# Graph attention layer with edge features, batch normalisation and final normalisation

A Trainium2 kernel in Tile, and a series of changes to it. Each change is traced through the code, then its result is given.

Edges come in tiles of 128; windows of up to four tiles are paired into groups, and a software-pipelined loop over the groups loads edge data, projects queries, forms scores on VectorE, takes clipped exponentials on ScalarE and sums messages per node with one-hot matmuls on TensorE. Key and value rows are read from the DRAM table `kvd`, mostly by indirect gathers on the GpSimd queue. For the groups in `row_plan`, the eighth tile is instead fetched row by row on the SP and Activation queues into a `byrow` tile, and each of its 128 DMAs adds 16 to a semaphore of `rows_in` on which VectorE waits in `rows_there`. All other order comes from Tile, which tracks dependencies, takes the extra edges that `pace` adds and hands out the slots of each tag. A tail finishes the last two groups, the batch statistics and the output stage, with `any_order` as the path taken when a flag is set.

## The inputs

The reference program's inputs, by name, type and shape:

~~~text
x: float32 [12500, 128]
src: int32 [212500]
dst: int32 [212500]
edge_attr_128: float32 [212500, 128]
L0_gnn_WQ: float32 [128, 128]
L0_gnn_WK: float32 [128, 128]
L0_gnn_WV: float32 [128, 128]
L0_gnn_WE: float32 [128, 128]
L0_gnn_bn_gamma: float32 [128]
L0_gnn_bn_beta: float32 [128]
~~~

## The kernel

This version passes the check below. Parts that the changes do not touch are left out, as marked.

~~~python
from contextlib import ExitStack
import concourse.bass as bass
import concourse.tile as tile
from concourse import mybir
from concourse.bass import ds
from concourse._compat import with_exitstack
F32 = mybir.dt.float32
BF16 = mybir.dt.bfloat16
U8 = mybir.dt.uint8
I32 = mybir.dt.int32
AF = mybir.ActivationFunctionType
OP = mybir.AluOpType
AX = mybir.AxisListType
ET = mybir.EngineType
P = 128
H = 8
DH = 16
W = P + H
G = 8
U = 4
WN = 64
CH = 512
NSLOT = 8
NX = 8
EARLY = 3
RUN = 64
ROWS = P
FIRST_ROW = 8
ROW_LAG = 3
SP_ROWS = 20
ACT_ROWS = 12
RQ = 4
NSEM = 6
LAST = [3, 2]
def plan(N, T):
    n, r = divmod(T - sum(LAST), U)
    sizes = [U] * n + [r] * (r > 0) + list(LAST)
    assert n > 1 and len(sizes) % 2 == 0
    starts = [sum(sizes[:g]) for g in range(len(sizes))]
    cuts = list(range(0, N - 64, CH)) + [N - 64, N]
    due = {}
    thr = [0.0] * len(sizes)
    for j, c in enumerate(cuts[1:]):
        need = (c + (64 if c < N - CH else 24)) * T
        g = next((g for g, t in enumerate(starts) if t * N >= need), None)
        if g is not None:
            due.setdefault(g, []).append(j)
            thr[g] = float(c)
    return sizes, starts, cuts, due, thr
def row_plan(sizes):
    full = sizes.count(U) // 2
    groups, end = [], P
    while FIRST_ROW + -(-end // (SP_ROWS + ACT_ROWS)) - 1 + ROW_LAG < full:
        groups.append(FIRST_ROW + -(-end // (SP_ROWS + ACT_ROWS)) - 1 + ROW_LAG)
        end += P
    return groups
def row_groups(sizes):
    return [2 * g for g in row_plan(sizes)]
@with_exitstack
def gnn_kernel(
    ctx: ExitStack,
    tc: tile.TileContext,
    x: bass.AP,
    xT: bass.AP,
    src: bass.AP,
    rsrc: bass.AP,
    dst: bass.AP,
    dstb: bass.AP,
    eaT: bass.AP,
    wq: bass.AP,
    wk: bass.AP,
    wv: bass.AP,
    we: bass.AP,
    gamma: bass.AP,
    beta: bass.AP,
    thr: bass.AP,
    out: bass.AP,
    slow_only: bool = False,
):
    nc = tc.nc
    N, D = out.shape
    T = src.shape[1]
    NW = dstb.shape[1]
    usizes, ustarts, cuts, due, _ = plan(N, T)
    NG = NW // 2
    sizes = [usizes[2 * g] + usizes[2 * g + 1] for g in range(NG)]
    starts = [ustarts[2 * g] for g in range(NG)]
    NCH = len(cuts) - 1
    assert D == P and NW == len(usizes)
    ctx.enter_context(tc.manual_schedule())
    consts = ctx.enter_context(tc.tile_pool(name="consts", bufs=1))
    dram = ctx.enter_context(tc.tile_pool(name="dram", bufs=1, space=bass.MemoryType.DRAM))
    rows = ctx.enter_context(tc.tile_pool(name="rows", bufs=1))
    lps = ExitStack()
    pps = ExitStack()
    psp = pps.enter_context(tc.tile_pool(name="psum", bufs=1, space=bass.MemoryType.PSUM))
    wp = lps.enter_context(tc.tile_pool(name="work", bufs=2))
    tps = ExitStack()
    tab = tps.enter_context(tc.tile_pool(name="table", bufs=1))
    late = []
    kvd = dram.tile([N, 2 * P], F32, name="kvd")
    at_half, half_rows = [], [0, 0]
    for w, k in enumerate(usizes):
        at_half.append(half_rows[w % 2])
        half_rows[w % 2] += k
    relT = [dram.tile([n, P], BF16, name=f"relT{h}") for h, n in enumerate(half_rows)]
    small_ps = psp.tile([P, 4, P], F32, name="ps_m", bufs=1)
    sum_ps = psp.tile([P, 4 * P], F32, name="ps_a", bufs=1)
    iota_ps, spare_ps = small_ps[:, 2, :], sum_ps[:, W:W + P]
    def exp_ps(g):
        c = (g % 2) * G * H
        return small_ps[:, 3, c:c + G * H].rearrange("p (t h) -> p t h", h=H)
    nxg = min(NX, sum(k == G for k in sizes))
    srcs = consts.tile([P, T], I32, name="srcs")
    nc.scalar.dma_start(srcs[:, :nxg * G], src[:, :nxg * G])
    w_kv = consts.tile([P, 2 * P], F32, name="w_kv")
    nc.sync.dma_start(w_kv[:, :P], wk)
    nc.sync.dma_start(w_kv[:, P:], wv)
    hx = consts.tile([P, N + P], F32, name="hx")
    cut = RUN * U
    loaded = [0]
    def load_xT(upto):
        while loaded[0] < min(upto, N):
            c = loaded[0]
            n = min(512 if c < 1024 else 1024, N - c)
            nc.sync.dma_start(hx[:, c:c + n], xT[:, c:c + n])
            loaded[0] += n
    load_xT(1024)
    base_i = consts.tile([P, NW], I32, name="base_i")
    rel_i = consts.tile([P, T], I32, name="rel_i")
    rel = rel_i.bitcast(F32)
    w_q = consts.tile([P, P], F32, name="w_q")
    w_e = consts.tile([P, P], F32, name="w_e")
    gb = consts.tile([P, 2], F32, name="gb")
    def load_rest():
        nc.scalar.dma_start(base_i, bass.AP(tensor=dstb.tensor, offset=dstb.offset, ap=[[0, P], [1, NW]]))
        nc.scalar.dma_start(rel_i[:, :cut], dst[:, :cut])
        for q, m, c, n, at in row_loads:
            nc.scalar.dma_start(row_ids[q % P:q % P + m, c:c + n], bass.AP(
                tensor=rsrc.tensor, offset=rsrc.offset + at, ap=[[n, m], [1, n]]))
        nc.scalar.dma_start(w_q, wq)
        nc.scalar.dma_start(w_e, we)
        nc.scalar.dma_start(srcs[:, nxg * G:cut], src[:, nxg * G:cut])
    def load_last():
        nc.scalar.dma_start(rel_i[:, cut:], dst[:, cut:])
        nc.scalar.dma_start(srcs[:, cut:], src[:, cut:])
        nc.scalar.dma_start(gb[:, 0:1], gamma)
        nc.scalar.dma_start(gb[:, 1:2], beta)
    io_i = wp.tile([P, 4, P], I32, name="xt", bufs=2)[:, 0, :]
    nc.gpsimd.iota(io_i, pattern=[[1, P]], base=0, channel_multiplier=0)
    pi_i = consts.tile([P, 1], I32, name="pi_i")
    nc.gpsimd.iota(pi_i, pattern=[[0, 1]], base=0, channel_multiplier=1)
    nc.vector.tensor_copy(iota_ps, io_i)
    piota = consts.tile([P, 1], F32, name="piota")
    nc.vector.tensor_copy(piota, pi_i)
    ident = consts.tile([P, P], F32, name="ident")
    nc.vector.tensor_scalar(ident, iota_ps, piota, None, op0=OP.is_equal)
    wiota = consts.tile([P, 1], F32, name="wiota")
    nc.vector.tensor_copy(wiota[:WN], piota[:WN])
    nc.vector.tensor_scalar(wiota[WN:], piota[WN:], float(-WN), None, op0=OP.add)
    cent = consts.tile([P, P], F32, name="cent")
    nc.vector.tensor_scalar(cent, ident, -1.0 / P, None, op0=OP.add)
    ones = consts.tile([P, 1], F32, name="ones")
    nc.vector.memset(ones, 1.0)
    ones_row = consts.tile([1, P], F32, name="ones_row")
    nc.vector.memset(ones_row, 1.0)
    eps = consts.tile([P, 1], F32, name="eps")
    nc.vector.memset(eps, 1e-5)
    nc.vector.memset(hx[:, N:], 0.0)
    stats = consts.tile([P, NCH, 6], F32, name="stats")
    KV, XG, SLOT, PAIR = {}, {}, {}, {}
# ... lines 172 to 175 left out
    def slot(i):
        return rows.tile([P, 2 * G * P], F32, name=f"slot{i}")
    first = slot(NSLOT).rearrange("p (h c d) -> p h c d", h=2, d=2 * P)
    def table_tile(q):
        return first[:, q % 4] if q % 4 < 2 else tab.tile([P, 4, 2 * P], F32, name="t", bufs=2)
    def kv_view(g, t):
        SLOT[g] = t[0]
        v = t[1].rearrange("p (g d) -> p g d", d=2 * P)
        KV[g] = lambda a, b, c, n=P: (v[:, a:b, c:c + n] if g not in by_row or b < G else
                                      by_row[g][:, :, c:c + n])
    def gather(out, table, e):
        return nc.gpsimd.indirect_dma_start(out=out, out_offset=None, in_=table,
                                            in_offset=bass.IndirectOffsetOnAxis(ap=srcs[:, e:e + 1], axis=0))
    queued = []
    def issue(n=0):
        while len(queued) > n:
            f, *a = queued.pop(0)
            f(*a)
    def pace(step):
        if queued:
            f, *a = queued.pop(0)
            tc.add_manual_dep(f(*a).ins, step.ins.name,
                              mybir.DependencyInfo(mybir.DependencyClass.Sync, mybir.DependencyReason.DATA),
                              reason="pace")
    by_row, fill = {}, {}
    row_loads = []
    n = SP_ROWS + ACT_ROWS
    row_tiles = row_plan(usizes)
    tot = len(row_tiles) * P
    for q in range(-(-tot // n)):
        fill[FIRST_ROW + q] = (q % P, q // P * n, q * n)
    for q in range(0, tot // n, P):
        row_loads.append((q, min(P, tot // n - q), q // P * n, n, q * n))
    if tot % n:
        q = tot // n
        row_loads.append((q, 1, q // P * n, tot % n, q * n))
    cols = -(-tot // (P * n)) * n
    by_row.update({g: None for g in row_tiles})
    rows_in = [tc.alloc_semaphore(f"rows_in{i}") for i in range(NSEM)]
    row_ids = consts.tile([P, cols], I32, name="row_ids")
    nc.vector.memset(row_ids, 0)
    kvb = kvd.bitcast(U8).rearrange("n d -> (n d)")
    def parts(g, a, b):
        return [(a, b - 1), (b - 1, b)] if g in by_row and b == G else [(a, b)]
    def fetch_rows(g, et, a, b):
        if g not in fill:
            return
        p, c, at = fill[g]
        b = min(b, tot - at)
        if b <= a:
            return
        eng = {ET.SP: nc.sync, ET.Activation: nc.scalar}[et]
        _, offs = nc.values_load_multi_w_load_instructions(
            row_ids[p:p + 1, c + a:c + b], engines=(et,), min_val=0, max_val=(N - 1) * 8 * P,
            skip_runtime_bounds_check_because="node ids")
        for r, off in enumerate(offs, at + a):
            k = row_tiles[r // P]
            if r % P == 0:
                by_row[k] = late[0].tile([P, 1, 2 * P], F32, name="byrow", bufs=3)
            d = eng.dma_start(by_row[k][r % P:r % P + 1, 0, :].bitcast(U8), kvb[ds(off, 8 * P)].unsqueeze(0))
            d.then_inc(rows_in[r // P % NSEM], 16)
            tc.no_tile_sem_insts.add(d.ins.name)
            tc.add_to_no_dep_group(f"rows{k}", d.ins)
    def rows_there(g):
        k = row_tiles.index(g)
        w = nc.vector.wait_ge(rows_in[k % NSEM], 16 * P * (k // NSEM + 1))
        tc.declare_fence(w.ins, group=f"rows{g}")
    def own(g, a, b, step):
        if g in by_row and b == G and b - a == 1:
            tc.declare_no_dep(step.ins, group=f"rows{g}", reason="the semaphore of the rows")
    def load_kv():
        while free and pending and table[0]:
            g = pending.pop(0)
            i = free.pop(0)
            kv_view(g, (i, slot(i)))
            for j in range(sizes[g] - (g in by_row)):
                queued.append((gather, KV[g](j, j + 1, 0, 2 * P).rearrange("p a d -> p (a d)"), kvd,
                               starts[g] + j))
            if not steady[0]:
                issue()
    for g in range(nxg):
# ... lines 257 to 260 left out
        for j in range(G):
            queued.append((gather, XG[g][:, j, :], x, g * G + j))
    for _ in range(11):
        f, *a = queued.pop(0)
        f(*a)
    turn = [0]
    def evac(o, i, act=None):
        turn[0] += 1
        if act or (act is None and turn[0] % 2):
            return nc.scalar.activation(o, i, AF.Copy)
        return nc.vector.tensor_copy(o, i)
    def wide():
        t = psp.tile([P, 4, P], F32, name=("ps_e", "ps_q")[turn[0] % 2], bufs=2)
        return t.rearrange("p (a b) d -> p a (b d)", b=2)
    def turned():
        return psp.tile([P, 4, P], F32, name="ps_t", bufs=2)
    XT = {}
    def turn_x(g, a, act=None):
        XT[g, a] = wp.tile([P, 4, P], F32, name="xt", bufs=2)
        ps = turned()
        for j in range(4):
            nc.tensor.transpose(ps[:, j, :], XG[g][:, a + j, :], ident)
        evac(XT[g, a], ps, act)
    def project(g, a, ps_kv, act=None):
        for c in (0, 2):
            ps = ps_kv()
            for j in (0, 1):
                nc.tensor.matmul(ps[:, j, :], XT[g, a][:, c + j, :], w_kv, start=True, stop=True)
            evac(KV[g](a + c, a + c + 2, 0, 2 * P), ps, act)
        if a and (g % 2 or g == nxg - 1):
            free.append(PAIR[g // 2])
            load_kv()
    def within(f, g):
        return f(g) if 0 <= g < NG else None
    runs = []
    for w, k in enumerate(usizes):
        if runs and runs[-1][2] == k and runs[-1][1] - runs[-1][0] < RUN:
            runs[-1][1] = w + 1
        else:
            runs.append([w, w + 1, k])
    def vw(a, r):
        return a[:, ustarts[r[0]]:ustarts[r[0]] + (r[1] - r[0]) * r[2]].rearrange("p (g k) -> p g k", k=r[2])
    def bc(a, r):
        return a[:, r[0]:r[1], None].to_broadcast([P, r[1] - r[0], r[2]])
    base_f = consts.tile([P, NW], F32, name="base_f")
    lim = consts.tile([P, NW], F32, name="lim")
    keep = consts.tile([P, NG], F32, name="keep")
    carry = consts.tile([P, NG], F32, name="carry")
    def locate():
        nc.vector.tensor_copy(base_f, base_i)
        nc.vector.tensor_sub(lim[:, :NW - 1], base_f[:, 1:], base_f[:, :NW - 1])
        nc.vector.memset(lim[:, NW - 1:], float(P))
        of = lim.rearrange("p (g h) -> p g h", h=2)
        for h in (0, 1):
            r = slice(h * WN, (h + 1) * WN)
            nc.vector.tensor_scalar(keep[r], of[r, :, h], wiota[r], None, op0=OP.is_gt)
            nc.vector.tensor_scalar(carry[r], of[r, :, h], wiota[r], None, op0=OP.is_equal)
        nc.vector.tensor_scalar(lim, lim, WN - 0.5, None, op0=OP.min)
    def place(r):
        nc.vector.tensor_copy(vw(rel, r), vw(rel_i, r))
        nc.vector.tensor_tensor(vw(rel, r), vw(rel, r), bc(base_f, r), op=OP.subtract)
        k = r[2]
        for w in range(r[0], r[1], P // (2 * k) * 2):
            z = min(w + P // (2 * k) * 2, r[1])
            stage = wp.tile([P, 4, P], F32, name="xt", bufs=2)[:, 0, :]
            spans, n = [], 0
            for v in range(w, min(w + 2, z)):
                c = len(range(v, z, 2))
                nc.vector.tensor_copy(stage[:, n:n + c * k].rearrange("p (g k) -> p g k", k=k),
                                      vw(rel, r)[:, v - r[0]:z - r[0]:2, :])
                spans.append((v, n, c * k))
                n += c * k
            ps = spare_ps
            nc.tensor.transpose(ps[:n], stage[:, :n], ident)
            row = wp.tile([P, P], BF16, name="relrow", bufs=2)
            nc.vector.tensor_copy(row[:n], ps[:n])
            for v, a, m in spans:
                nc.scalar.dma_start(relT[v % 2][at_half[v]:at_half[v] + m, :], row[a:a + m])
    RB = {}
    def load_quad(q):
        t = late[0].tile([P, RQ, U * P], BF16, name="rbq", bufs=2)
        for h in (0, 1):
            nc.sync.dma_start(t[h * WN:(h + 1) * WN].rearrange("p k d -> p (k d)"), bass.AP(
                tensor=relT[h].tensor, offset=relT[h].offset + at_half[2 * RQ * q + h] * P,
                ap=[[0, WN], [1, RQ * U * P]]))
        for k in range(RQ):
            RB[RQ * q + k] = t[:, k, :]
    quads = range(-(-2 * FIRST_ROW // RQ), sizes.count(G) // RQ)
    def load_rel(g):
        if g // RQ in quads:
            return
        RB[g] = wp.tile([P, U * P], BF16, name="rb", bufs=2)
        for h in (0, 1):
            n = usizes[2 * g + h]
            nc.sync.dma_start(RB[g][h * WN:(h + 1) * WN, :n * P], bass.AP(
                tensor=relT[h].tensor, offset=relT[h].offset + at_half[2 * g + h] * P, ap=[[0, WN], [1, n * P]]))
    mv = consts.tile([P, 2], F32, name="mv")
    ab = consts.tile([P, 2], F32, name="ab")
    flat = stats.rearrange("p c k -> p (c k)")
    NPRE = NCH - 3
    pre = consts.tile([P, 3], F32, name="pre")
    nc.vector.memset(pre[:, 0:1], 1.0)
    npre = consts.tile([P, 3], F32, name="npre")
    nc.vector.memset(npre, float(cuts[NPRE]))
    nc.vector.memset(npre[:, 1:2], 1.0)
    def norm_first():
        nc.vector.bn_aggr(pre[:, 1:3], stats[:, :NPRE, :])
        nc.vector.tensor_tensor(stats[:, NPRE - 1, 3:6], pre, npre, op=OP.mult)
    def norm_scale(at=0):
        nc.vector.bn_aggr(mv, flat[:, at:])
        nc.scalar.activation(ab[:, 0:1], mv[:, 1:2], AF.Sqrt, bias=eps)
        nc.vector.reciprocal(ab[:, 0:1], ab[:, 0:1])
        nc.vector.tensor_mul(ab[:, 0:1], ab[:, 0:1], gb[:, 0:1])
    def norm_shift():
        nc.vector.tensor_mul(ab[:, 1:2], ab[:, 0:1], mv[:, 0:1])
        nc.vector.tensor_sub(ab[:, 1:2], gb[:, 1:2], ab[:, 1:2])
    warm = consts.tile([P, 1], F32, name="warm")
    bad = consts.tile([P, len(runs) + 1], F32, name="bad")
    bad_i = consts.tile([1, 1], I32, name="bad_i")
    def check(i):
        if i < len(runs):
            tmp = wp.tile([P, 4, P], F32, name="xt", bufs=2).rearrange("p a b -> p (a b)")[:, :RUN * U] \
# ... lines 383 to 388 left out
        elif i == len(runs):
            t, thr_s = (wp.tile([P, 4, P], F32, name="xt", bufs=2).rearrange("p a b -> p (a b)")[0:1, :NW]
# ... lines 391 to 396 left out
        elif i == len(runs) + 1:
            t = wp.tile([P, 1], F32, name="bad1", bufs=1)
# ... lines 399 to 405 left out
    NY = -(-N // B4)
    XR = {}
    todo = list(range(NY))
    def width(i):
        return min(B4, N - i * B4)
    def load_x():
        t = slot(free.pop(0))
        for k in range(4):
            if todo:
                i = todo.pop(0)
                XR[i] = t[:, k * B4:(k + 1) * B4]
                nc.sync.dma_start(XR[i][:, :width(i)], xT[:, i * B4:i * B4 + width(i)])
    EA, OH, OT, Q3, XW, BASE, MSG, QE, OS, AT, AGG, WT, PW = ({} for _ in range(13))
    def nt(g):
        return sizes[g]
    def halves(g):
        return [(0, usizes[2 * g]), (usizes[2 * g], nt(g))]
    def load(g):
        n = nt(g)
        EA[g] = wp.tile([P, G, P], F32, name="ea", bufs=3)
        nc.sync.dma_start(EA[g][:, :n, :].rearrange("p a b -> p (a b)"),
                          eaT[:, starts[g] * P:(starts[g] + n) * P])
    def project_main(g):
        half = [table_tile(2 * (g % 2) + a) for a in (0, 1)]
        KV[g] = lambda a, b, c, n=P: half[a // 4][:, a % 4:a % 4 + b - a, c:c + n]
        turn_x(g, 0, True)
        turn_x(g, 4, True)
        yield
        for a in (0, 4):
            project(g, a, lambda: turned().rearrange("p (a b) d -> p a (b d)", b=2), True)
            yield
    def q_window(g):
        _, BASE[g] = nc.values_load_multi_w_load_instructions(
            base_i[0:1, 2 * g:2 * g + 2], engines=(ET.Activation,), min_val=0, max_val=N,
            skip_runtime_bounds_check_because="node ids")
        XW[g] = wp.tile([P, P], F32, name="xw", bufs=8)
        for h in (0, 1):
            nc.scalar.activation(XW[g][:, h * WN:(h + 1) * WN], hx[:, ds(BASE[g][h], WN)], AF.Copy)
    def onehot(g):
        n, m = usizes[2 * g], usizes[2 * g + 1]
        t = wp.tile([P, U * P + U * WN], F32, name="oh", bufs=2)
        one = t[:, :n * P].rearrange("p (a b) -> p a b", b=P)
        two = t[:, U * P:U * P + m * WN].rearrange("p (a b) -> p a b", b=WN)
        OH[g] = [one[:, j, :] for j in range(n)] + [two[:, j, :] for j in range(m)]
        r = rel[:, starts[g]:starts[g] + nt(g)]
        nc.vector.tensor_tensor(one, iota_ps[:, None, :].to_broadcast([P, n, P]),
                                r[:, :n, None].to_broadcast([P, n, P]), op=OP.is_equal)
        nc.vector.tensor_scalar(one[:, :, WN], r[:, :n], lim[:, 2 * g:2 * g + 1], None, op0=OP.is_equal)
        nc.vector.tensor_tensor(two, iota_ps[:, None, :WN].to_broadcast([P, m, WN]),
                                r[:, n:, None].to_broadcast([P, m, WN]), op=OP.is_equal)
    def turned_onehot(g):
        OT[g] = wp.tile([P, U * P], BF16, name="ot", bufs=2)
        if usizes[2 * g] == usizes[2 * g + 1] == U:
            nc.vector.tensor_scalar(OT[g], RB[g], wiota, None, op0=OP.is_equal)
        else:
            for h in (0, 1):
                r, m = slice(h * WN, (h + 1) * WN), usizes[2 * g + h] * P
                nc.vector.tensor_scalar(OT[g][r, :m], RB[g][r, :m], wiota[r], None, op0=OP.is_equal)
    PQ, QR = {}, {}
    def q_mm(g):
        PQ[g] = small_ps[:, 0, :]
        return nc.tensor.matmul(PQ[g], XW[g], w_q, start=True, stop=True)
    def q_hi(g):
        Q3[g] = wp.tile([P, 3, P], BF16, name="q3", bufs=2)
        nc.scalar.activation(Q3[g][:, 0, :], PQ[g], AF.Copy, scale=0.25)
    def q_mid(g):
        QR[g] = wp.tile([P, P], F32, name="qr", bufs=1)
        nc.vector.scalar_tensor_tensor(QR[g], PQ[g], 0.25, Q3[g][:, 0, :], op0=OP.mult, op1=OP.subtract)
        nc.scalar.activation(Q3[g][:, 1, :], QR[g], AF.Copy)
    def q_lo(g):
        nc.vector.tensor_sub(Q3[g][:, 2, :], QR[g], Q3[g][:, 1, :])
    def ehqe(g):
        QE[g], WT[g] = [], []
        for a, b in halves(g):
            eh = psp.tile([P, U * P], F32, name="ps_e", bufs=2)[:, :(b - a) * P]
            nc.tensor.matmul(eh, w_e, EA[g][:, a:b, :].rearrange("p a b -> p (a b)"), start=True, stop=True)
            t = wp.tile([P, U * P], F32, name="wt", bufs=2)
            nc.scalar.activation(t[:, :(b - a) * P], eh, AF.Copy)
            WT[g].append(t)
            QE[g].append(psp.tile([P, U * P], F32, name="ps_q", bufs=2)[:, :(b - a) * P])
        for k in range(3):
            for h, (a, b) in enumerate(halves(g)):
                r = slice(h * WN, (h + 1) * WN)
                nc.tensor.matmul(QE[g][h], Q3[g][r, k, :], OT[g][r, :(b - a) * P], start=(k == 0), stop=(k == 2))
    def both(g, h):
        a, b = halves(g)[h]
        t = WT[g][h][:, :(b - a) * P]
        nc.vector.tensor_tensor(t, t, QE[g][h], op=OP.mult)
    def turn_back(g):
        PW[g] = []
        for h, (a, b) in enumerate(halves(g)):
            ps = turned()
            for j in range(b - a):
                nc.tensor.transpose(ps[:, j, :], WT[g][h][:, j * P:(j + 1) * P], ident)
            PW[g].append(ps)
    PR, SS, RZ = {}, {}, {}
    def products(g, hs=(0, 1)):
        if 0 in hs:
            PR[g] = wp.tile([P, G, P], F32, name="p", bufs=1)
        for i in hs:
            a, b = halves(g)[i]
            for c, d in parts(g, a, b):
                if d - c == 1 and g in by_row:
                    rows_there(g)
                step = nc.vector.tensor_tensor(PR[g][:, c:d, :], KV[g](c, d, 0), PW[g][i][:, c - a:d - a, :], op=OP.mult)
                own(g, c, d, step)
    def scores(g, h=None):
        a, b = (0, nt(g)) if h is None else halves(g)[h]
        if not h:
            SS[g] = wp.tile([P, G, H], F32, name="s", bufs=1)
        nc.vector.tensor_reduce(SS[g][:, a:b, :], PR[g][:, a:b, :].rearrange("p t (h d) -> p t h d", d=DH),
                                axis=AX.X, op=OP.add)
    def clip_exp(g, h=None):
        a, b = (0, nt(g)) if h is None else halves(g)[h]
        if not h:
            MSG[g] = wp.tile([P, G, W], F32, name="msg", bufs=2)
        s = SS[g][:, a:b, :]
        nc.vector.tensor_scalar(s, s, 5.0, -5.0, op0=OP.min, op1=OP.max)
        nc.scalar.activation(exp_ps(g)[:, a:b, :], s, AF.Exp)
        nc.scalar.activation(MSG[g][:, a:b, P:], s, AF.Exp)
    def message(g, h=None):
        if h is not None:
            ranges = parts(g, *halves(g)[h])
        else:
            ranges = halves(g) if g < nxg and g not in SLOT else parts(g, 0, sizes[g])
        for a, b in ranges:
            step = nc.vector.tensor_tensor(
                MSG[g][:, a:b, :P].rearrange("p t (h d) -> p t h d", d=DH),
                KV[g](a, b, P).rearrange("p t (h d) -> p t h d", d=DH),
                exp_ps(g)[:, a:b, :, None].to_broadcast([P, b - a, H, DH]), op=OP.mult)
            own(g, a, b, step)
        if g in SLOT and h != 0:
            free.append(SLOT[g])
            load_kv()
    def gather_sum(g):
        AGG[g] = sum_ps[:, :W]
        n = usizes[2 * g]
        for j in [*range(n - 1), *range(n, nt(g)), n - 1]:
            if g and j == n - 1:
                nc.tensor.matmul(AGG[g][0:1, :], carry[WN:, g - 1:g], OS[g - 1][WN:], start=False, stop=False)
            nc.tensor.matmul(AGG[g][WN if j >= n else 0:], OH[g][j], MSG[g][:, j, :], start=(j == 0),
                             stop=(j == n - 1))
    def sums_out(g):
        OS[g] = wp.tile([P, W], F32, name="os", bufs=2)
        nc.scalar.activation(OS[g], AGG[g], AF.Copy)
    def denom(g):
        RZ[g] = wp.tile([P, H], F32, name="rz", bufs=2)
        nc.vector.tensor_scalar(RZ[g], OS[g][:, P:], 1e-6, None, op0=OP.add)
    def recip(g):
        nc.vector.reciprocal(RZ[g], RZ[g])
    def attn(g):
        AT[g] = wp.tile([P, P], F32, name="at", bufs=1)
        nc.vector.scalar_tensor_tensor(
            AT[g].rearrange("p (h d) -> p h d", d=DH), OS[g][:, :P].rearrange("p (h d) -> p h d", d=DH),
            keep[:, g:g + 1], RZ[g][:, :, None].to_broadcast([P, H, DH]), op0=OP.mult, op1=OP.mult)
    NEW = {}
    def add_x(g):
        NEW[g] = ps = (psp.tile([P, 4, P], F32, name="ps_t", bufs=2)[:, 0, :] if NG - 3 <= g < NG - 1 else
                       small_ps[:, 1, :])
        nc.tensor.matmul(ps, AT[g], ident, start=True, stop=False)
        return nc.tensor.matmul(ps, ident, XW[g], start=False, stop=True)
    def x_out(g):
        for h in (0, 1):
            nc.scalar.activation(hx[:, ds(BASE[g][h], WN)], NEW[g][:, h * WN:(h + 1) * WN], AF.Copy)
    def bn_part(j):
        nc.vector.bn_stats(stats[:, j, :], hx[:, cuts[j]:cuts[j + 1]])
    NB = -(-N // P)
# ... lines 573 to 593 left out
    NQ = -(-NB // 4)
    early = min(EARLY, nxg)
    piece = {}
    for k in range(2 * early):
        piece.setdefault(3 + k * (NQ - 4) // (2 * early), []).append((k // 2, 4 * (k % 2)))
    def both_halves(g):
        both(g, 0)
        both(g, 1)
# ... lines 602 to 608 left out
    for q in range(NQ):
# ... lines 610 to 622 left out
        k = q - first_step
        if 0 <= k < len(steps):
            for f, *a in steps[k]:
                f(*a)
    while queued:
        f, *a = queued.pop(0)
        f(*a)
    table[0] = True
# ... lines 631 to 633 left out
    q_hi(2)
    both_halves(0)
    q_mid(2)
    turn_back(0)
    ehqe(1)
    onehot(0)
    within(load, 2)
    turned_onehot(2)
    load_rel(3)
    q_window(3)
    load_rel(4)
    load(3)
    done = set()
    first_check, every = NG // 8, max(1, NG // (2 * len(runs) + 4))
    assert first_check + every * (len(runs) + 1) < NG
    steady[0] = True
    def bn_parts(a, b):
        for w in range(a, b):
            for j in due.get(w, []):
                bn_part(j)
                done.add(j)
    AHEAD = [0, 1, 2, 3, 4, 5, 6, 12, 18]
    RING = ["ps_e", "ps_e", "ps_q", "ps_q", "ps_t", "ps_t", "ps_a", "ps_m"]
    def blocks(i):
        n = width(i)
        return [(k, min(P, n - k * P)) for k in range(-(-n // P))]
    def part_of_x(i, ps):
        for k, m in blocks(i):
            nc.tensor.matmul(ps[:m, k, :], XR[i][:, k * P:k * P + m], cent, start=(k == 0), stop=False)
    PX = {}
    def ahead(i):
        if i in AHEAD:
            r = RING[i % len(RING)]
            PX[i] = psp.tile([P, 4, P], F32, name=r, bufs=RING.count(r))
            part_of_x(i, PX[i])
    def within_checks(g):
        if g >= first_check and (g - first_check) % every == 0:
            check((g - first_check) // every)
    def share(g):
        denom(g)
        recip(g)
        attn(g)
    for g in range(NG - 2):
        within(load, g + 4)
        within(load_rel, g + 5)
        if (g + 6) % RQ == 0 and (g + 6) // RQ in quads:
            load_quad((g + 6) // RQ)
        fetch_rows(g, ET.SP, 0, SP_ROWS)
        within(products, g)
        within(both_halves, g + 1)
        step = within(add_x, g - 3)
        step = within(q_mm, g + 3) or step
        if step is not None and queued and g >= FIRST_ROW + 4:
            pace(step)
        issue()
        within(gather_sum, g - 1)
        if g + 1 < nxg and g + 1 not in SLOT:
            for _ in project_main(g + 1):
                pass
# ... lines 693 to 698 left out
        within(q_lo, g + 2)
        within(denom, g - 2)
        within(recip, g - 2)
        within(attn, g - 2)
        within(q_window, g + 4)
        within(turned_onehot, g + 3)
        within(ehqe, g + 2)
        within(q_mid, g + 3)
        fetch_rows(g, ET.Activation, SP_ROWS, SP_ROWS + ACT_ROWS)
        within(message, g)
        within(onehot, g + 1)
        if g == 2:
            load_last()
        for r in runs[1:]:
            if g == max(4, r[0] // 2 - 12):
                place(r)
        within_checks(g)
        while free and todo and not pending:
            load_x()
        bn_parts(2 * g - 5, 2 * g - 3)
        if g == NG - 5:
            assert done >= set(range(NPRE))
            norm_first()
        if g == 4:
            nc.vector.tensor_scalar(row_ids, row_ids, 8 * P, None, op0=OP.mult)
        if g == FIRST_ROW - 1:
            tps.close()
            late.append(tps.enter_context(tc.tile_pool(name="late", bufs=1)))
        if g == FIRST_ROW - 2:
            free.append(NSLOT)
            load_kv()
    last = NG - 1
    g = last - 1
    assert not any(k >= g for k in fill)
    within_checks(g)
    within_checks(last)
    flag = [nc.values_load(bad_i[0:1, 0:1], min_val=0, max_val=1 << 20,
                           skip_runtime_bounds_check_because="a count")]
    share(g - 2)
    gather_sum(g - 1)
    sums_out(g - 1)
    products(g, (0,))
    both_halves(last)
    step = add_x(g - 3)
    if queued:
        pace(step)
    issue()
    x_out(g - 3)
    products(g, (1,))
    turn_back(last)
    add_x(g - 2)
    scores(g)
# ... lines 751 to 753 left out
    ahead(1)
    share(g - 1)
    message(g, 0)
    message(g, 1)
    while free and todo:
        load_x()
    gather_sum(g)
    sums_out(g)
    onehot(last)
    products(last, (0,))
    scores(last, 0)
    clip_exp(last, 0)
# ... lines 766 to 800 left out
    def last_stage(fin, bank, PX):
        Y, PY, V = {}, {}, {}
        pick = fin.tile([P, P], BF16, name="pick", bufs=1)
# ... lines 804 to 806 left out
        shift = fin.tile([P, P], BF16, name="shift", bufs=1)
        scaled_cent = fin.tile([P, P], F32, name="scaled_cent", bufs=1)
        def residual(i):
            c, n = i * B4, width(i)
            if i in AHEAD:
                return
            Y[i] = fin.tile([P, B4], F32, name="y", bufs=8)
            y, h = Y[i][:, :n], hx[:, c:c + n]
            if i in on_vector:
                nc.vector.scalar_tensor_tensor(y, h, ab[:, 0:1], XR[i][:, :n], op0=OP.mult, op1=OP.add)
            else:
                nc.gpsimd.tensor_scalar(y, h, ab[:, 0:1], ab[:, 1:2], op0=OP.mult, op1=OP.add)
                nc.gpsimd.tensor_tensor(y, y, XR[i][:, :n], op=OP.add)
        def split_shift():
            ps = bank(7)[:65, 0, :]
            nc.tensor.matmul(ps, ab[:, 1:2].to_broadcast([P, 65]), cent, start=True, stop=True)
            rest = fin.tile([P, P], F32, name="rest", bufs=1)
            mid = fin.tile([P, P], BF16, name="mid", bufs=1)
            nc.scalar.activation(shift[:65], ps, AF.Copy)
            nc.vector.tensor_sub(rest[:65], ps, shift[:65])
            residual(8)
            nc.scalar.activation(mid[:65], rest[:65], AF.Copy)
            nc.scalar.activation(shift[32:33], mid[32:33], AF.Copy)
            nc.vector.tensor_sub(shift[64:65], rest[64:65], mid[64:65])
# ... lines 831 to 852 left out
        def spread(p):
            nb = len(blocks(p[-1]))
            return V[p[0]][:, :len(p), :nb, 0]
        def variance(p):
            v = fin.tile([P, 2, 4, 1], F32, name="v", bufs=4)
# ... lines 858 to 860 left out
            for h, i in sorted(enumerate(p), key=lambda e: e[1] not in by_reduce):
                if i in by_reduce:
                    sq4 = fin.tile([P, 4, P], F32, name="sq4", bufs=2)
                    nc.scalar.activation(sq4, PY[i], AF.Square, scale=P ** -0.5)
                    nc.vector.tensor_reduce(v[:, h, :, 0], sq4, axis=AX.X, op=OP.add)
                else:
                    sq = fin.tile([P, P], F32, name="sq")
# ... lines 868 to 871 left out
        def scaled(p):
            v = V[p[0]]
            nc.vector.reciprocal(spread(p), spread(p))
            o = fin.tile([P, 2, 4, P], F32, name="o")
# ... lines 876 to 900 left out
    with tc.tile_pool(name="fin", bufs=3) as fin:
        last_stage(fin, lambda i: psp.tile([P, 4, P], F32, name=RING[i % 8], bufs=RING.count(RING[i % 8])), PX)
    pps.close()
    with tc.If(flag[0] != 0):
        any_order(tc, N, T, hx, xT, src, dst, eaT, w_q, w_e, kvd, dram, ident, stats, cuts)
        norm_scale()
        with tc.tile_pool(name="fin", bufs=3) as fin, \
                tc.tile_pool(name="fps", bufs=8, space=bass.MemoryType.PSUM) as fps:
            last_stage(fin, lambda i: fps.tile([P, 4, P], F32, name="ps_y", bufs=8), {})
def any_order(tc, N, T, hx, xT, src, dst, eaT, w_q, w_e, kvd, dram, ident, stats, cuts):
    nc = tc.nc
    NB = -(-N // P)
    qd = dram.tile([NB * P + P, P], F32, name="qd")
    acc = dram.tile([NB * P + P, W], F32, name="acc")
    with tc.tile_pool(name="ao", bufs=1) as ap, \
            tc.tile_pool(name="ao_ps", bufs=1, space=bass.MemoryType.PSUM) as pp:
        nc.sync.dma_start(hx[:, :N], xT)
        zero = ap.tile([P, W], F32, name="zero")
        nc.vector.memset(zero, 0.0)
        for b in range(NB + 1):
            nc.sync.dma_start(acc[b * P:(b + 1) * P, :], zero)
            qs = ap.tile([P, P], F32, name="qs", bufs=2)
            if b < NB:
                n = min(P, N + P - b * P)
                ps = pp.tile([P, P], F32, name="ps_q", bufs=2)
# ... lines 926 to 930 left out
        si = ap.tile([P, 1], I32, name="si")
        di = ap.tile([P, 1], I32, name="di")
        df = ap.tile([P, 1], F32, name="df")
        ea = ap.tile([P, P], F32, name="ea1")
        kv = ap.tile([P, 2 * P], F32, name="kv1")
        qe = ap.tile([P, P], F32, name="qe1")
        ac = ap.tile([P, W], F32, name="ac1")
        sel = ap.tile([P, P], F32, name="sel")
        s = ap.tile([P, H], F32, name="s1")
        msg = ap.tile([P, W], F32, name="msg1")
        with tc.For_i(0, T) as t:
# ... lines 942 to 951 left out
            dt = pp.tile([P, P], F32, name="ps_d")
            nc.tensor.transpose(dt, df.to_broadcast([P, P]), ident)
            nc.vector.tensor_scalar(sel, dt, df, None, op0=OP.is_equal)
            eh = pp.tile([P, P], F32, name="ps_e1")
# ... lines 956 to 964 left out
            sm = pp.tile([P, W], F32, name="ps_s")
# ... lines 966 to 969 left out
        for b in range(NB):
            n = min(P, N - b * P)
            a = ap.tile([P, W], F32, name="a", bufs=2)
            nc.sync.dma_start(a, acc[b * P:(b + 1) * P, :])
            r = ap.tile([P, H], F32, name="r", bufs=2)
            nc.vector.tensor_scalar(r, a[:, P:], 1e-6, None, op0=OP.add)
            nc.vector.reciprocal(r, r)
            at = ap.tile([P, P], F32, name="at1", bufs=2)
# ... lines 978 to 980 left out
            ps = pp.tile([P, P], F32, name="ps_q", bufs=2)
# ... lines 982 to 985 left out
def lay_out(x, src, dst, edge_attr_128, L0_gnn_WQ, L0_gnn_WK, L0_gnn_WV, L0_gnn_WE, L0_gnn_bn_gamma,
# ... lines 987 to 989 left out
    N, E = x.shape[0], src.shape[0]
    T = -(-E // P)
    sizes, starts, _, _, thr = plan(N, T)
    def tiles(a, fill):
        p = np.full((T * P,), fill, np.int32)
        p[:E] = a
        return np.ascontiguousarray(p.reshape(T, P).T)
# ... lines 997 to 1014 left out
def kernel(**inputs):
# ... lines 1016 to 1018 left out
    N = np.asarray(inputs["x"]).shape[0]
    arrays = lay_out(**inputs)
    nc = bacc.Bacc("TRN2", target_bir_lowering=False, num_devices=1)
    args = [nc.dram_tensor(k, a.shape, mybir.dt.from_np(a.dtype), kind="ExternalInput").ap()
            for k, a in arrays.items()]
    args.append(nc.dram_tensor("out", (N, P), F32, kind="ExternalOutput").ap())
# ... lines 1025 to 1029 left out
~~~

## The check

Each version is built for the chip and then run in the instruction-level simulator with its race detector on. The run must end, and the outputs must be finite and agree with the reference within bounds. A version can fail by a data race (a PSUM bank conflict among them), a semaphore race, a deadlock, NaN or inf, wrong values, a read of memory that it has not written, or a refusal by the build. The simulator fills memory that was never written with NaN and refuses most reads of bytes that still belong to an earlier tile. Tile gives a tile its slot at its first write; tiles of one tag take their slots in the order in which the code first writes them, while other ready work may be reordered; a deadlock over slots is found when the kernel is built.

## Change 1, to the kernel above

~~~diff
--- before.py
+++ after.py
@@ -26,7 +26,7 @@
 RUN = 64
 ROWS = P
 FIRST_ROW = 8
-ROW_LAG = 3
+ROW_LAG = 2
 SP_ROWS = 20
 ACT_ROWS = 12
 RQ = 4
@@ -231,7 +231,7 @@
         for r, off in enumerate(offs, at + a):
             k = row_tiles[r // P]
             if r % P == 0:
-                by_row[k] = late[0].tile([P, 1, 2 * P], F32, name="byrow", bufs=3)
+                by_row[k] = late[0].tile([P, 1, 2 * P], F32, name="byrow", bufs=2)
             d = eng.dma_start(by_row[k][r % P:r % P + 1, 0, :].bitcast(U8), kvb[ds(off, 8 * P)].unsqueeze(0))
             d.then_inc(rows_in[r // P % NSEM], 16)
             tc.no_tile_sem_insts.add(d.ins.name)
@@ -349,7 +349,7 @@
     def load_rel(g):
         if g // RQ in quads:
             return
-        RB[g] = wp.tile([P, U * P], BF16, name="rb", bufs=2)
+        RB[g] = wp.tile([P, U * P], BF16, name="rb", bufs=3)
         for h in (0, 1):
             n = usizes[2 * g + h]
             nc.sync.dma_start(RB[g][h * WN:(h + 1) * WN, :n * P], bass.AP(
@@ -435,9 +435,13 @@
             project(g, a, lambda: turned().rearrange("p (a b) d -> p a (b d)", b=2), True)
             yield
     def q_window(g):
-        _, BASE[g] = nc.values_load_multi_w_load_instructions(
-            base_i[0:1, 2 * g:2 * g + 2], engines=(ET.Activation,), min_val=0, max_val=N,
-            skip_runtime_bounds_check_because="node ids")
+        if g not in BASE:
+            n = 2 if g % 2 == 0 and g + 1 < NG else 1
+            _, at = nc.values_load_multi_w_load_instructions(
+                base_i[0:1, 2 * g:2 * (g + n)], engines=(ET.Activation,), min_val=0, max_val=N,
+                skip_runtime_bounds_check_because="node ids")
+            for k in range(n):
+                BASE[g + k] = at[2 * k:2 * k + 2]
         XW[g] = wp.tile([P, P], F32, name="xw", bufs=8)
         for h in (0, 1):
             nc.scalar.activation(XW[g][:, h * WN:(h + 1) * WN], hx[:, ds(BASE[g][h], WN)], AF.Copy)
@@ -734,11 +738,13 @@
     within_checks(last)
     flag = [nc.values_load(bad_i[0:1, 0:1], min_val=0, max_val=1 << 20,
                            skip_runtime_bounds_check_because="a count")]
-    share(g - 2)
+    denom(g - 2)
+    recip(g - 2)
+    products(g, (0,))
+    both_halves(last)
+    attn(g - 2)
     gather_sum(g - 1)
     sums_out(g - 1)
-    products(g, (0,))
-    both_halves(last)
     step = add_x(g - 3)
     if queued:
         pace(step)
~~~

The change sets ROW_LAG to 2, byrow to two buffers and rb to three, lets q_window load the bases of two groups at once, and reorders the tail around attn. Two things are to be checked: whether each byrow slot has been read by products and message before a later tile's row DMAs write it, and whether BASE[g] still holds its group's values at x_out.

With `ROW_LAG = 2`, `row_plan` yields groups 8 + 4 - 1 + 2 = 13, 17, 21 and on. Row tile k is written in iterations 8 + 4k to 11 + 4k and read by `products` and `message` in iteration 13 + 4k. With `bufs=2` its slot goes to tile k + 2, whose first row DMA comes in iteration 16 + 4k. Both readers stand three iterations earlier and need nothing from that tile, so the slot release holds the DMA behind both reads and no circle arises.

For an even g, `q_window` loads words 2g to 2g + 3 of `base_i`, and `at[2 * k:2 * k + 2]` is windows 2(g + k) and 2(g + k) + 1. The test `g + 1 < NG` keeps the slice within its 2 · NG words. The printed calls come in rising order, so `if g not in BASE` lets no entry be assigned twice. Register allocation is left to the build as before, and `x_out(g)` uses the values of g.

In the tail, `attn(g - 2)` needs the single `at` slot that `add_x(g - 3)` reads. Neither that matmul nor `gather_sum(g - 1)` ahead of it uses `AT[g - 2]` or anything that VectorE does after `attn(g - 2)`, so the slot comes free.

Verdict: it passes the check.

Result: the version passed the check.

## Change 2, to the kernel above

~~~diff
--- before.py
+++ after.py
@@ -238,7 +238,7 @@
             tc.add_to_no_dep_group(f"rows{k}", d.ins)
     def rows_there(g):
         k = row_tiles.index(g)
-        w = nc.vector.wait_ge(rows_in[k % NSEM], 16 * P * (k // NSEM + 1))
+        w = nc.vector.wait_ge(rows_in[k % NSEM], 16 * P * (k // NSEM + 1) - 16)
         tc.declare_fence(w.ins, group=f"rows{g}")
     def own(g, a, b, step):
         if g in by_row and b == G and b - a == 1:
~~~

The change lowers by 16 the rows_in value that rows_there waits for before a group's byrow tile is read. Two things are to be checked: whether all P row DMAs of the group have landed when the wait passes, and whether the reads in products and message, declared free of dependencies by own, are ordered behind every one of those DMAs.

Row tile 0 is filled in iterations 8 to 11, each issuing 20 DMAs on SP and 12 on Activation. That makes 128 DMAs of 16 increments, 2048 on `rows_in[0]`. Group 14, the first in `row_plan`, now waits for 16 · 128 · 1 - 16 = 2032. Any 127 finished DMAs supply that number, whichever row is the missing one. The Trainium skill, page "DMA: Bandwidth & Descriptors", states that DMAs of both queues run on the same 16 engines, that a later one can finish first, and that only the full count means all data landed. A row can therefore still be in flight when the wait passes.

`own` declares the reads of part (7, 8) in `products` and `message` free of group `rows14`, and `no_tile_sem_insts` keeps Tile's semaphore off these DMAs. The `wait_ge` is the only thing that orders the reads behind the writes, and it is 16 increments short. VectorE can read a partition of `byrow` before its DMA writes it. Which increments release the wait is undetermined: a semaphore race on `rows_in[0]`, harmful on a chip too.

Verdict: it fails with a semaphore race.

Result: the version failed with a semaphore race.

~~~text
SemaphoreRace: DVE (I-3140) waits for semaphore $100 rows_in0 >= 2032, which can be met by Activation (I-2025) (incremented it to 16), SP (I-1906) (incremented it to 32), Activation (I-2026) (incremented it to 48), SP (I-1907) (incremented it to 64), Activation (I-2027) (incremented it to 80), SP (I-1908) (incremented it to 96), Activation (I-2028) (incremented it to 112), SP (I-1909) (incremented it to 128), Activation (I-2029) (incremented it to 144), SP (I-1910) (incremented it to 160), Activation (I-2030) (incremented it to 176), SP (I-1911) (incremented it to 192), Activation (I-2031) (incremented it to 208), SP (I-1912) (incremented it to 224), Activation (I-2032) (incremented it to 240), SP (I-1913) (incremented it to 256), Activation (I-2033) (incremented it to 272), SP (I-1914) (incremented it to 288), Activation (I-2034) (incremented it to 304), SP (I-1915) (incremented it to 320), Activation (I-2035) (incremented it to 336), SP (I-1916) (incremented it to 352), Activation (I-2036) (incremented it to 368), SP (I-1917) (incremented it to 384), SP (I-1918) (incremented it to 400), SP (I-1919) (incremented it to 416), SP (I-1920) (incremented it to 432), SP (I-1921) (incremented it to 448), Activation (I-2232) (incremented it to 464), SP (I-1922) (incremented it to 480), A [cut]
~~~

## Change 3, on top of change 1

~~~diff
--- before.py
+++ after.py
@@ -25,10 +25,12 @@
 EARLY = 3
 RUN = 64
 ROWS = P
-FIRST_ROW = 8
+FIRST_ROW = 3
+LATE = 8
 ROW_LAG = 2
 SP_ROWS = 20
-ACT_ROWS = 12
+ACT_ROWS = 18
+WORDS = 4
 RQ = 4
 NSEM = 6
 LAST = [3, 2]
@@ -48,11 +50,12 @@
             thr[g] = float(c)
     return sizes, starts, cuts, due, thr
 def row_plan(sizes):
-    full = sizes.count(U) // 2
+    full, n = sizes.count(U) // 2, SP_ROWS + ACT_ROWS
     groups, end = [], P
-    while FIRST_ROW + -(-end // (SP_ROWS + ACT_ROWS)) - 1 + ROW_LAG < full:
-        groups.append(FIRST_ROW + -(-end // (SP_ROWS + ACT_ROWS)) - 1 + ROW_LAG)
+    while FIRST_ROW + -(-end // n) - 1 + ROW_LAG < full:
+        groups.append(max(NX, FIRST_ROW + -(-end // n) - 1 + ROW_LAG))
         end += P
+    assert sorted(set(groups)) == groups
     return groups
 def row_groups(sizes):
     return [2 * g for g in row_plan(sizes)]
@@ -135,9 +138,7 @@
     def load_rest():
         nc.scalar.dma_start(base_i, bass.AP(tensor=dstb.tensor, offset=dstb.offset, ap=[[0, P], [1, NW]]))
         nc.scalar.dma_start(rel_i[:, :cut], dst[:, :cut])
-        for q, m, c, n, at in row_loads:
-            nc.scalar.dma_start(row_ids[q % P:q % P + m, c:c + n], bass.AP(
-                tensor=rsrc.tensor, offset=rsrc.offset + at, ap=[[n, m], [1, n]]))
+        load_row_ids()
         nc.scalar.dma_start(w_q, wq)
         nc.scalar.dma_start(w_e, we)
         nc.scalar.dma_start(srcs[:, nxg * G:cut], src[:, nxg * G:cut])
@@ -202,14 +203,23 @@
     n = SP_ROWS + ACT_ROWS
     row_tiles = row_plan(usizes)
     tot = len(row_tiles) * P
+    sp_step = -(-SP_ROWS // WORDS) * WORDS
+    act_at = 2 * sp_step
+    act_step = -(-ACT_ROWS // WORDS) * WORDS
+    pairs = tot // (2 * n)
+    assert pairs < P
+    row_loads.append((0, 0, [[2 * n, pairs], [n, 2], [1, SP_ROWS]], 0, sp_step))
+    row_loads.append((0, act_at, [[2 * n, pairs], [n, 2], [1, ACT_ROWS]], SP_ROWS, act_step))
+    for k in (0, 1):
+        left = tot - 2 * n * pairs - k * n
+        at = (2 * pairs + k) * n
+        for c, a, m in ((k * sp_step, 0, SP_ROWS), (act_at + k * act_step, SP_ROWS, ACT_ROWS)):
+            m = min(m, left - a)
+            if m > 0:
+                row_loads.append((pairs, c, [[1, 1], [1, 1], [1, m]], at + a, m))
     for q in range(-(-tot // n)):
-        fill[FIRST_ROW + q] = (q % P, q // P * n, q * n)
-    for q in range(0, tot // n, P):
-        row_loads.append((q, min(P, tot // n - q), q // P * n, n, q * n))
-    if tot % n:
-        q = tot // n
-        row_loads.append((q, 1, q // P * n, tot % n, q * n))
-    cols = -(-tot // (P * n)) * n
+        fill[FIRST_ROW + q] = q
+    cols = act_at + 2 * act_step
     by_row.update({g: None for g in row_tiles})
     rows_in = [tc.alloc_semaphore(f"rows_in{i}") for i in range(NSEM)]
     row_ids = consts.tile([P, cols], I32, name="row_ids")
@@ -217,21 +227,30 @@
     kvb = kvd.bitcast(U8).rearrange("n d -> (n d)")
     def parts(g, a, b):
         return [(a, b - 1), (b - 1, b)] if g in by_row and b == G else [(a, b)]
+    def load_row_ids():
+        for p, c, ap, at, step in row_loads:
+            m, k, w = (d[1] for d in ap)
+            nc.scalar.dma_start(
+                row_ids[p:p + m, c:c + k * step].rearrange("p (k w) -> p k w", w=step)[:, :, :w],
+                bass.AP(tensor=rsrc.tensor, offset=rsrc.offset + at, ap=ap))
+    def offsets(q, et):
+        c, w, m = (0, sp_step, SP_ROWS) if et == ET.SP else (act_at, act_step, ACT_ROWS)
+        _, offs = nc.values_load_multi_w_load_instructions(
+            row_ids[q // 2:q // 2 + 1, c + q % 2 * w:c + (q % 2 + 1) * w], engines=(et,), min_val=0,
+            max_val=(N - 1) * 8 * P, skip_runtime_bounds_check_because="node ids")
+        return offs[:m]
     def fetch_rows(g, et, a, b):
         if g not in fill:
             return
-        p, c, at = fill[g]
+        at = fill[g] * n
         b = min(b, tot - at)
         if b <= a:
             return
         eng = {ET.SP: nc.sync, ET.Activation: nc.scalar}[et]
-        _, offs = nc.values_load_multi_w_load_instructions(
-            row_ids[p:p + 1, c + a:c + b], engines=(et,), min_val=0, max_val=(N - 1) * 8 * P,
-            skip_runtime_bounds_check_because="node ids")
-        for r, off in enumerate(offs, at + a):
+        for r, off in zip(range(at + a, at + b), offsets(fill[g], et)):
             k = row_tiles[r // P]
             if r % P == 0:
-                by_row[k] = late[0].tile([P, 1, 2 * P], F32, name="byrow", bufs=2)
+                by_row[k] = rows.tile([P, 1, 2 * P], F32, name="byrow", bufs=2)
             d = eng.dma_start(by_row[k][r % P:r % P + 1, 0, :].bitcast(U8), kvb[ds(off, 8 * P)].unsqueeze(0))
             d.then_inc(rows_in[r // P % NSEM], 16)
             tc.no_tile_sem_insts.add(d.ins.name)
@@ -345,7 +364,7 @@
                 ap=[[0, WN], [1, RQ * U * P]]))
         for k in range(RQ):
             RB[RQ * q + k] = t[:, k, :]
-    quads = range(-(-2 * FIRST_ROW // RQ), sizes.count(G) // RQ)
+    quads = range(-(-2 * LATE // RQ), sizes.count(G) // RQ)
     def load_rel(g):
         if g // RQ in quads:
             return
@@ -640,6 +659,7 @@
     q_mid(2)
     turn_back(0)
     ehqe(1)
+    nc.vector.tensor_scalar(row_ids, row_ids, 8 * P, None, op0=OP.mult)
     onehot(0)
     within(load, 2)
     turned_onehot(2)
@@ -687,7 +707,7 @@
         within(both_halves, g + 1)
         step = within(add_x, g - 3)
         step = within(q_mm, g + 3) or step
-        if step is not None and queued and g >= FIRST_ROW + 4:
+        if step is not None and queued and g >= LATE + 4:
             pace(step)
         issue()
         within(gather_sum, g - 1)
@@ -723,12 +743,10 @@
         if g == NG - 5:
             assert done >= set(range(NPRE))
             norm_first()
-        if g == 4:
-            nc.vector.tensor_scalar(row_ids, row_ids, 8 * P, None, op0=OP.mult)
-        if g == FIRST_ROW - 1:
+        if g == LATE - 1:
             tps.close()
             late.append(tps.enter_context(tc.tile_pool(name="late", bufs=1)))
-        if g == FIRST_ROW - 2:
+        if g == LATE - 2:
             free.append(NSLOT)
             load_kv()
     last = NG - 1
~~~

The change starts row fetching at group 3, raises ACT_ROWS to 18, packs row_ids two steps to a partition, scales it earlier and moves byrow to the rows pool. Two things are to be checked: whether offsets finds each step's ids where row_loads put them in row_ids, and whether each byrow slot's readers finish before the DMAs of the tile that reuses it.

Here n = 38, `sp_step` and `act_step` are 20 and `act_at` is 40. The first load puts ids 76p + 38k + 0..19 on partition p from column 20k; the second puts ids 20 + 76p + 38k + 0..17 from column 40 + 20k. With q = 2p + k these are step q's ids, and `offsets` reads partition q // 2 from column 20(q % 2) or 40 + 20(q % 2); `offs[:m]` drops Activation's two padding words. The leftover entries use partition `pairs` and the same columns. `load_rest` loads these ids before `w_e`, the multiply by `8 * P` follows `ehqe(1)`, which reads `w_e`, and fetching starts later, in iteration 3.

Let X = 128(k + 1) / 38. Tile k is read in iteration ceil(X) + 4, that is 8, 11, 15, 18 and on. Tile k + 2, next in its slot, is first written in iteration 3 + floor(X + 3.37), never before ceil(X) + 5. The readers precede those DMAs in the code, so the slot release orders them without a circle. The `rows` pool is open before the loop, so the first write has its slot.

Verdict: it passes the check.

Result: the version passed the check.

## Change 4, to the kernel above

~~~diff
--- before.py
+++ after.py
@@ -26,7 +26,7 @@
 RUN = 64
 ROWS = P
 FIRST_ROW = 8
-ROW_LAG = 3
+ROW_LAG = 2
 SP_ROWS = 20
 ACT_ROWS = 12
 RQ = 4
@@ -238,7 +238,7 @@
             tc.add_to_no_dep_group(f"rows{k}", d.ins)
     def rows_there(g):
         k = row_tiles.index(g)
-        w = nc.vector.wait_ge(rows_in[k % NSEM], 16 * P * (k // NSEM + 1))
+        w = nc.vector.wait_ge(rows_in[k % NSEM], 16 * P * (k // NSEM + 1) - 16)
         tc.declare_fence(w.ins, group=f"rows{g}")
     def own(g, a, b, step):
         if g in by_row and b == G and b - a == 1:
~~~

The change sets ROW_LAG to 2, so fetched rows are used one group sooner, and lowers by 16 the rows_in value that rows_there waits for. Two things are to be checked: whether every row of a group's byrow tile has landed when the wait passes, and whether all its row DMAs are issued before the group that row_plan now assigns to them.

Each row tile gets 128 DMAs, 20 on SP and 12 on Activation in each of four iterations, and each adds 16 to its semaphore: 2048 for row tile 0 on `rows_in[0]`. The wait for its group is now 16 · 128 · 1 - 16 = 2032, which any 127 finished DMAs satisfy. By the Trainium skill, page "DMA: Bandwidth & Descriptors", completion is not in issue order across the 16 engines, and an intermediate count does not tell which bytes have landed. The missing 16 can belong to any row, so a partition of `byrow` can still be unwritten when VectorE goes on.

`row_plan` now gives groups 13, 17, 21 and on, while row tile k is issued in iterations 8 + 4k to 11 + 4k. All DMAs of a tile are therefore issued before iteration 13 + 4k, and this place holds. Issue is not arrival, though. `own` takes the reads of part (7, 8) out of Tile's dependencies on group `rows{g}`, so the short `wait_ge` alone orders them. For group 13 it lets a DMA race with the read, and the wait on `rows_in[0]` has no fixed set of increments behind it.

Verdict: it fails with a semaphore race.

Result: the version failed with a semaphore race.

~~~text
SemaphoreRace: DVE (I-2933) waits for semaphore $100 rows_in0 >= 2032, which can be met by Activation (I-2025) (incremented it to 16), SP (I-1906) (incremented it to 32), Activation (I-2026) (incremented it to 48), SP (I-1907) (incremented it to 64), Activation (I-2027) (incremented it to 80), SP (I-1908) (incremented it to 96), Activation (I-2028) (incremented it to 112), SP (I-1909) (incremented it to 128), Activation (I-2029) (incremented it to 144), SP (I-1910) (incremented it to 160), Activation (I-2030) (incremented it to 176), SP (I-1911) (incremented it to 192), Activation (I-2031) (incremented it to 208), SP (I-1912) (incremented it to 224), Activation (I-2032) (incremented it to 240), SP (I-1913) (incremented it to 256), Activation (I-2033) (incremented it to 272), SP (I-1914) (incremented it to 288), Activation (I-2034) (incremented it to 304), SP (I-1915) (incremented it to 320), Activation (I-2035) (incremented it to 336), SP (I-1916) (incremented it to 352), Activation (I-2036) (incremented it to 368), SP (I-1917) (incremented it to 384), SP (I-1918) (incremented it to 400), SP (I-1919) (incremented it to 416), SP (I-1920) (incremented it to 432), SP (I-1921) (incremented it to 448), Activation (I-2229) (incremented it to 464), SP (I-1922) (incremented it to 480), A [cut]
~~~
